# A change to a kernel

A Trainium2 kernel in raw Bass. Each change is traced through the code before it is run; then its result is given, and at the end why.

## The inputs

From the reference program:

~~~python
kernel_name = 'mk_flamingo_gated_d4_seqx_r8_059d29'
~~~

The reference program's inputs, by name, type and shape:

~~~text
x: float32 [16, 128, 128]
ctx_1024: float32 [16, 128, 128]
mask_BxS2_bk0: bool [16, 128]
mask_BxSxS2_ik1: int32 [16, 128, 128]
g_xattn: float32 [4]
g_ffn: float32 [4]
L0_xattn_wq: float32 [128, 128]
L0_xattn_wk: float32 [128, 128]
L0_xattn_wv: float32 [128, 128]
L0_xattn_wo: float32 [128, 128]
L0_ffn_router_w: float32 [8, 128]
L0_ffn_router_b: float32 [8]
L0_ffn_expert_w: float32 [8, 128, 128]
L0_ffn_expert_b: float32 [8, 128]
L1_xattn_Wq: float32 [1024, 128]
L1_xattn_Wk: float32 [1024, 128]
L1_xattn_Wv: float32 [1024, 128]
L1_xattn_Wu: float32 [128, 1024]
L1_xattn_bu: float32 [128]
L1_xattn_qn_w: float32 [64]
L1_xattn_qn_b: float32 [64]
L1_xattn_kn_w: float32 [64]
L1_xattn_kn_b: float32 [64]
L1_ffn_Wr: float32 [128, 8]
L1_ffn_br: float32 [8]
L1_ffn_W_up: float32 [4, 128, 341]
L1_ffn_b_up: float32 [4, 341]
L1_ffn_W_down: float32 [8, 341, 128]
L1_ffn_b_down: float32 [8, 128]
L2_xattn_Wq: float32 [128, 1024]
L2_xattn_Wkv: float32 [128, 2048]
L2_xattn_Wout: float32 [1024, 128]
L2_xattn_b_out: float32 [128]
L2_ffn_gate_w1: float32 [128, 128]
L2_ffn_gate_b1: float32 [128]
L2_ffn_gate_w2: float32 [8, 128]
L2_ffn_gate_b2: float32 [8]
L2_ffn_W1: float32 [512, 128]
L2_ffn_b1: float32 [512]
L2_ffn_W2: float32 [128, 512]
L2_ffn_b2: float32 [128]
L2_ffn_TW1: float32 [8, 512, 128]
L2_ffn_Tb1: float32 [8, 512]
L2_ffn_TW2: float32 [8, 128, 512]
L2_ffn_Tb2: float32 [8, 128]
L3_xattn_gamma: float32 [128]
L3_xattn_beta: float32 [128]
L3_ffn_Wq: float32 [128, 128]
L3_ffn_Wk: float32 [128, 128]
L3_ffn_Wv: float32 [128, 128]
L3_ffn_Wo: float32 [128, 128]
L3_ffn_bo: float32 [128]
L3_ffn_Wr: float32 [128, 8]
L3_ffn_We1: float32 [8, 128, 512]
L3_ffn_be1: float32 [8, 512]
L3_ffn_We2: float32 [8, 512, 128]
L3_ffn_be2: float32 [8, 128]
L3_ffn_ln1_g: float32 [128]
L3_ffn_ln1_b: float32 [128]
L3_ffn_ln2_g: float32 [128]
L3_ffn_ln2_b: float32 [128]
~~~

## The kernel

This version passes the check below. Parts that the changes do not touch are left out, as marked.

~~~python
from contextlib import ExitStack
import numpy as np
import concourse.bass as bass
from concourse import mybir
F32 = mybir.dt.float32
I32 = mybir.dt.int32
U32 = mybir.dt.uint32
U8 = mybir.dt.uint8
BF16 = mybir.dt.bfloat16
ALU = mybir.AluOpType
ACT = mybir.ActivationFunctionType
AX = mybir.AxisListType
B, S, D = 16, 128, 128
H = 16
# ... lines 15 to 17 left out
TOP = 4
LOG_EXP = "natural_log_exp_and_others"
def await_count(engine, semaphore, count):
    engine.wait_ge(semaphore, count)
    if not isinstance(count, int):
        engine.nop(nofuse=True)
class Item:
    def __init__(self, turn, offset, unroll, total):
        self.turn, self.offset, self.unroll = turn, offset, unroll
        self.number = turn * unroll + offset
        self.alive = not isinstance(turn, int) or 0 <= self.number < total
# ... lines 29 to 37 left out
    def slot(self, buffers):
        return self.offset % buffers
    def part(self, parts):
        return self.turn * (self.unroll // parts) + self.offset // parts, self.offset % parts
    def older_than(self, k):
        return not isinstance(self.turn, int) or self.number >= k
# ... lines 44 to 55 left out
def col(tensor, index, width=128):
    if isinstance(index, int):
        return tensor[:, index * width:(index + 1) * width]
    return tensor[:, bass.ds(index * width, width)]
class Norm:
    def __init__(self, nc, ctx, name, shared, eps=EPS):
        self.nc, self.k, self.eps = nc, shared, eps
        sem = lambda what: nc.alloc_semaphore(f"{name}_norm_{what}")
# ... lines 64 to 66 left out
        self.stats = ctx.enter_context(nc.sbuf_tensor(f"{name}_stats", [128, 2, 8], F32))
# ... lines 68 to 93 left out
    def transpose(self, pe, item, out):
        await_count(pe, self.normed, item.number + 1)
        pe.transpose(out, self.xn[:, item.slot(2), :], self.k.ident[:, :]).then_inc(self.turned, 1)
# ... lines 97 to 99 left out
def stage_input_norm(nc, k):
    with ExitStack() as ctx:
        sem = lambda what: nc.alloc_semaphore(f"in_{what}")
        stats = ctx.enter_context(nc.sbuf_tensor("in_stats", [128, B, 6], F32))
        moments = ctx.enter_context(nc.sbuf_tensor("in_moments", [128, B, 2], F32))
# ... lines 105 to 134 left out
def stage_correlation(nc, k):
    with ExitStack() as ctx:
        sem = lambda what: nc.alloc_semaphore(f"cor_{what}")
        sb = lambda what, shape, dt=F32: ctx.enter_context(nc.sbuf_tensor(f"cor_{what}", shape, dt))
# ... lines 139 to 144 left out
        copied, spectra, spectra_kept = sem("copied"), sem("spectra"), sem("spectra_kept")
# ... lines 146 to 250 left out
        rows = sb("rows", [128, B * 8])
        chain, exp_ready, shifted = sem("chain"), sem("exp_ready"), sem("shifted")
        with nc.Block(no_gpsimd_drain=True) as block:
            @block.vector
            def _(dve):
# ... lines 256 to 261 left out
                w3 = w[:, :].rearrange("p (b i) -> p b i", i=TOP)
# ... lines 263 to 282 left out
        moments, stats = sb("moments", [128, B, 2]), sb("stats", [128, B, 6])
# ... lines 284 to 286 left out
        v_bank, mix_bank, g_bank, y_bank = k.ps[0:2], k.ps[2:4], k.ps[4:6], k.ps[6:8]
# ... lines 288 to 374 left out
        last = dve.bn_aggr(moments[:, b, :], stats[:, b, :])
# ... lines 376 to 402 left out
def router_softmax(nc, k, name):
    with ExitStack() as ctx:
        top = ctx.enter_context(nc.sbuf_tensor(f"{name}_top", [128, B], F32))
        chain, shifted, exped = (nc.alloc_semaphore(f"{name}_{what}")
# ... lines 407 to 448 left out
def stage_experts_0(nc, k):
# ... lines 450 to 455 left out
        chain = nc.alloc_semaphore("e0_pick")
# ... lines 457 to 475 left out
    with ExitStack() as ctx:
        moments = ctx.enter_context(nc.sbuf_tensor("e0_moments", [128, B, 2], F32))
        add_experts_0(nc, k, moments)
        norm_pass(nc, k, "e0", moments)
def add_experts_0(nc, k, moments):
    with ExitStack() as ctx:
        sem = lambda what: nc.alloc_semaphore(f"e0_{what}")
        xs = ctx.enter_context(nc.sbuf_tensor("e0_xs", [128, 2, 2, D], F32))
        stats = ctx.enter_context(nc.sbuf_tensor("e0_stats", [128, B, 6], F32))
        staged, experts_done, summed = sem("staged"), sem("experts_done"), sem("summed")
        updated, sums_taken = sem("updated"), sem("sums_taken")
        scaled = ctx.enter_context(nc.sbuf_tensor("e0_scaled", [128, 2 * H * 64], F32))
# ... lines 488 to 547 left out
def stage_head_attention(nc, k, name, wq, wk, wv, wo, bias_row, gate, qk_norm=None, key_mask=None):
    W = 64
# ... lines 550 to 557 left out
    with ExitStack() as ctx:
        sem = lambda what: nc.alloc_semaphore(f"{name}_{what}")
        sb = lambda what, shape, dt=F32: ctx.enter_context(nc.sbuf_tensor(f"{name}_{what}", shape, dt))
        xs, cs, cv = sb("xs", [128, 2, D]), sb("cs", [128, 2, D]), sb("cv", [128, 2, D])
        qT, kD = sb("qT", [128, 2, 8 * 128]), sb("kD", [128, 2, 8, 2, 128])
        va, oT = sb("va", [128, 2, H, W + 1]), sb("oT", [128, 2, 8 * 128])
        shifted, probs, pT = sb("shifted", [128, 2, 512]), sb("probs", [128, 2, 512]), sb("pT", [128, 2, 512])
        mx, rec, on = sb("mx", [128, 2, 4]), sb("rec", [128, 2, 4]), sb("on", [128, 2, 256])
        if qk_norm is not None:
            sq, ssq, qn = sb("sq", [128, 512]), sb("ssq", [128, 2, 8]), sb("qn", [128, 2, 512])
        staged, v_staged, cleared = sem("staged"), sem("v_staged"), sem("cleared")
# ... lines 569 to 571 left out
        scored, maxed, subtracted, exped = sem("scored"), sem("maxed"), sem("subtracted"), sem("exped")
        p_turned, p_kept = sem("p_turned"), sem("p_kept")
        v_projected, v_kept, weighted = sem("v_projected"), sem("v_kept"), sem("weighted")
        inverted, o_normed, o_turned, o_kept = sem("inverted"), sem("o_normed"), sem("o_turned"), sem("o_kept")
        y_done = sem("y_done")
        norm = Norm(nc, ctx, name, k)
        score_bank, turn_bank = [k.ps[0], k.ps[1]], [k.ps[2], k.ps[3]]
        value_bank, project_bank, qkt_bank, out_bank = k.ps[4], k.ps[5], k.ps[6], k.ps[7]
# ... lines 580 to 596 left out
        def _(pe):
# ... lines 598 to 638 left out
            def scores(i):
# ... lines 640 to 643 left out
                bank = score_bank[i.slot(2)]
# ... lines 645 to 722 left out
        def _(act):
# ... lines 724 to 740 left out
            def keep_qk(i):
                m, (b, g), p = i.number, i.part(4), (i.offset // 4) % 2
                await_count(act, qk_turned if qk_norm is not None else qk_projected, m + 1)
                bank = qkt_bank if qk_norm is not None else project_bank
# ... lines 745 to 807 left out
        def _(dve):
# ... lines 809 to 819 left out
            def normalise_o(i):
                m, p = i.number, i.slot(2)
                await_count(dve, inverted, m + 1)
                if i.older_than(2):
                    await_count(dve, o_turned, m - 1)
                dve.tensor_tensor(on[:, p, :].rearrange("p (h w) -> p h w", h=4), o[:, :, 0:W],
                                  rec[:, p, :].unsqueeze(2).to_broadcast([128, 4, W]),
                                  ALU.mult).then_inc(o_normed, 1)
# ... lines 828 to 836 left out
            def maxima(i):
                await_count(dve, scored, i.number + 1)
                dve.tensor_reduce(mx[:, i.slot(2), :], score_bank[i.slot(2)][:, :].rearrange("p (h s) -> p h s", h=4),
                                  AX.X, ALU.max).then_inc(maxed, 1)
            def subtract(i):
# ... lines 842 to 845 left out
                dve.tensor_tensor(shifted[:, p, :].rearrange("p (h s) -> p h s", h=4),
                                  score_bank[p][:, :].rearrange("p (h s) -> p h s", h=4),
                                  mx[:, p, :].unsqueeze(2).to_broadcast([128, 4, S]),
                                  ALU.subtract).then_inc(subtracted, 1)
# ... lines 850 to 871 left out
def batch_of(item):
    return Item(item.turn, item.offset // 4, item.unroll // 4, B)
def centre_projections(act, k, halves, means, meaned):
    W, HEADS = 64, 2 * H
# ... lines 876 to 898 left out
def choose_tokens(nc, k, early):
# ... lines 900 to 903 left out
    with ExitStack() as ctx:
        sem = lambda what: nc.alloc_semaphore(f"choice_{what}")
        sb = lambda what, shape, dt=F32: ctx.enter_context(nc.sbuf_tensor(f"choice_{what}", shape, dt))
        floor, cand = sb("floor", [128, E], I32), sb("cand", [128, TRIED + 1, E], I32)
        above = sb("above", [128, B, TRIED, E], BF16)
        ones_bf = sb("ones", [128, 128], BF16)
# ... lines 910 to 914 left out
        chain, compared, counted, split, ranked = (sem("chain"), sem("compared"), sem("counted"), sem("split"),
                                                   sem("ranked"))
        with nc.Block(no_gpsimd_drain=True) as block:
            @block.vector
            def _(dve):
# ... lines 920 to 953 left out
                for reach in (1, 2, 4, 8):
                    dve.wait_ge(chain, done)
                    dve.tensor_tensor(sums[:, 1 - p, 1 + reach:, :], sums[:, p, 1 + reach:, :],
                                      sums[:, p, 1:B + 1 - reach, :], ALU.add).then_inc(chain, 1)
# ... lines 958 to 960 left out
                dve.tensor_tensor(rank[:, :, :], sums[:, p, 0:B, :],
                                  k.ps[3][:, 0:B * E].rearrange("p (b e) -> p b e", e=E), ALU.add).then_inc(chain, 1)
                dve.tensor_reduce(left[:, :], k.ps[1][:, 0:B * E].rearrange("p (b e) -> p e b", e=E), AX.X,
                                  ALU.add).then_inc(chain, 1)
                dve.wait_ge(chain, done + 2)
                dve.tensor_scalar(left[:, :], left[:, :], -1.0, float(CAP), ALU.mult, ALU.add).then_inc(chain, 1)
# ... lines 967 to 972 left out
                dve.tensor_tensor(rank[:, :, :], rank[:, :, :], over[:, :, :], ALU.add).then_inc(chain, 1)
# ... lines 974 to 1003 left out
def expert_quads(nc, k, name, groups, blocks, per_group, up, up_bias, down, function, finish_of, wait_for,
# ... lines 1005 to 1011 left out
    with ExitStack() as ctx:
        sem = lambda what: nc.alloc_semaphore(f"{name}_{what}")
        hidden = ctx.enter_context(nc.sbuf_tensor(f"{name}_hidden", [128, 2, NB, 512], F32))
        up_done, hidden_ready, down_done, added = (sem("up_done"), sem("hidden_ready"), sem("down_done"),
                                                   sem("added"))
        finish = finish_of(ctx)
        block = ctx.enter_context(nc.Block(no_gpsimd_drain=True))
        UPS = 3 if NB == 3 else 2
        up_bank, down_bank, turn_bank = k.ps[0:UPS], k.ps[3:7], k.ps[7]
# ... lines 1021 to 1030 left out
        def _(pe):
            for w in wait_for:
                pe.wait_ge(k.loaded[w], 16)
            def body(at):
                i = at(0)
                if i.alive and not is_ready(i):
                    m, (q, g) = i.number, i.part(groups)
                    for f, rows in enumerate(blocks):
# ... lines 1039 to 1041 left out
                        bank = up_bank_of(i, f)
# ... lines 1043 to 1045 left out
                if i.alive:
# ... lines 1047 to 1050 left out
                    for j in range(4):
                        if i.older_than(1):
                            await_count(pe, added, m * ADDS - ADDS + (j + 1) * per_group)
# ... lines 1054 to 1074 left out
        def _(dve):
            def body(at):
                i = at(1)
                if i.alive:
                    m, (q, g) = i.number, i.part(groups)
                    for j in range(4):
                        await_count(dve, down_done, m * 4 + j + 1)
                        total = col(k.XN, 4 * q + j)
                        for e in range(per_group):
                            n = m * ADDS + j * per_group + e
                            if e:
                                await_count(dve, added, n)
                            elif i.older_than(1):
                                await_count(dve, added, n - ADDS + per_group)
                            dve.scalar_tensor_tensor(
                                out=total, in0=down_bank[j][:, e * D:(e + 1) * D],
                                scalar=gate_column(k, 4 * q + j, g * per_group + e), in1=total,
                                op0=ALU.mult, op1=ALU.add).then_inc(added, 1)
                finish.vector(dve, batch_at(at), turn_bank, added, ADDS * groups)
            sweep(dve, 4 * groups, groups, finish.depth * pace + FINISH, body)
class UpdateFinish:
    depth = 0
    def __init__(self, nc, ctx, k, name, moments, gate):
        self.k, self.moments, self.gate = k, moments, gate
        sem = lambda what: nc.alloc_semaphore(f"{name}_{what}")
        self.updated, self.summed, self.spread, self.noted = sem("updated"), sem("summed"), sem("spread"), sem("noted")
        self.stats = ctx.enter_context(nc.sbuf_tensor(f"{name}_stats", [128, 8], F32))
# ... lines 1102 to 1105 left out
    def vector(self, dve, batch, bank, added, per_quad):
# ... lines 1107 to 1111 left out
        await_count(dve, added, q * per_quad + per_quad)
        dve.scalar_tensor_tensor(out=x, in0=col(self.k.XN, n), scalar=self.k.tg[:, self.gate:self.gate + 1], in1=x,
                                 op0=ALU.mult, op1=ALU.add).then_inc(self.updated, 1)
# ... lines 1115 to 1117 left out
        dve.bn_stats(self.stats[:, 0:6], x).then_inc(self.summed, 1)
        await_count(dve, self.summed, n + 1)
        dve.bn_aggr(self.stats[:, 6:8], self.stats[:, 0:6]).then_inc(self.spread, 1)
        await_count(dve, self.spread, n + 1)
        dve.tensor_copy(col(self.moments[:, :, :].rearrange("p b m -> p (b m)"), n, 2),
                        self.stats[:, 6:8]).then_inc(self.noted, 1)
def stage_experts_1(nc, k):
# ... lines 1125 to 1130 left out
    with ExitStack() as ctx:
        moments = ctx.enter_context(nc.sbuf_tensor("e1_moments", [128, B, 2], F32))
# ... lines 1133 to 1141 left out
def norm_pass(nc, k, name, moments):
    with ExitStack() as ctx:
        logged, rstd, normed, turned = (nc.alloc_semaphore(f"{name}_pass_{what}") for what in (
            "logged", "rstd", "normed", "turned"))
        block = ctx.enter_context(nc.Block(no_gpsimd_drain=True))
        bank = k.ps[0:4]
# ... lines 1148 to 1169 left out
def stage_modulated_mlp(nc, k):
    F, NM, J = 512, E + 1, 8
    R = NM * J
    CHUNKS, PER_CHUNK = 8, 4
    BANKS = CHUNKS * PER_CHUNK
    with ExitStack() as ctx:
        sem = lambda what: nc.alloc_semaphore(f"mod_{what}")
        sb = lambda what, shape, dt=F32: ctx.enter_context(nc.sbuf_tensor(f"mod_{what}", shape, dt))
# ... lines 1178 to 1187 left out
        def load_chunk(sp, n):
            rows = k.mod_weights[n * 4 * R:(n + 1) * 4 * R, :]
            sp.dma_start(slots[n % 5].rearrange("p (r f) -> p r f", r=4),
                         rows.rearrange("(r p) f -> p r f", p=R)).then_inc(loaded[n], 16)
        with nc.Block(no_gpsimd_drain=True) as block:
# ... lines 1193 to 1213 left out
            def _(act):
# ... lines 1215 to 1227 left out
                act.activation(column_bias[:, :], k.ps[5][:, 0:4 * B], ACT.Copy).then_inc(biases_kept, 1)
# ... lines 1229 to 1243 left out
        stats, moments = sb("stats", [128, 2, 8]), sb("moments", [128, B, 2])
# ... lines 1245 to 1256 left out
        with nc.Block(no_gpsimd_drain=True) as block:
# ... lines 1258 to 1315 left out
            def _(act):
                for n in range(0, BANKS, 2):
                    act.wait_ge(mixed, n + 1)
                    act.activation(rows_of(n), bank_of(n), ACT.Copy).then_inc(kept_act, 1)
                def keep_w2(n):
# ... lines 1321 to 1323 left out
                    act.activation(w2[:, n % 2, :], k.ps[6 + n % 2][:, :], ACT.Copy).then_inc(w2_ready, 1)
# ... lines 1325 to 1341 left out
            def _(dve):
# ... lines 1343 to 1352 left out
                for n in range(B):
                    if n + 2 < B:
                        keep_w1(n + 2)
                    x, p = col(k.X, n), n % 2
                    dve.wait_ge(y_done, n + 1)
                    dve.scalar_tensor_tensor(out=x, in0=k.ps[2 + p][:, 0:128], scalar=k.tg[:, 6:7], in1=x,
                                             op0=ALU.mult, op1=ALU.add).then_inc(updated, 1)
                    dve.wait_ge(updated, n + 1)
                    dve.bn_stats(stats[:, p, 0:6], x).then_inc(summed, 1)
                    dve.wait_ge(summed, n + 1)
                    dve.bn_aggr(moments[:, n, :], stats[:, p, 0:6]).then_inc(spread, 1)
        norm_pass(nc, k, "mod", moments)
def stage_masked_attention(nc, k):
    NEG = -9e15
    with ExitStack() as ctx:
        sem = lambda what: nc.alloc_semaphore(f"single_{what}")
        sb = lambda what, shape, dt=F32: ctx.enter_context(nc.sbuf_tensor(f"single_{what}", shape, dt))
# ... lines 1370 to 1372 left out
        o, stats, x_stats = sb("o", [128, 2, 512]), sb("stats", [128, 4, 6]), sb("x_stats", [128, B, 6])
        spread, moments = sb("spread", [128, 2, 4, 2]), sb("moments", [128, B, 2])
        marked, opened, scaled, based = sem("marked"), sem("opened"), sem("scaled"), sem("based")
        summed, x_summed, updated = sem("summed"), sem("x_summed"), sem("updated")
        scored, chain, shifted, exped = sem("scored"), sem("chain"), sem("shifted"), sem("exped")
        turned, kept, weighted, varied, logged, rstd = (sem(w) for w in ("turned", "kept", "weighted", "varied",
                                                                         "logged", "rstd"))
        with nc.Block(no_gpsimd_drain=True) as block:
# ... lines 1381 to 1385 left out
            def _(pool):
                pool.wait_ge(k.loaded["mask_ik1"], 16)
                for q in range(4):
                    if q:
                        pool.wait_ge(opened, 2 * q)
                    if q >= 2:
                        pool.wait_ge(shifted, q - 1)
# ... lines 1393 to 1396 left out
                    pool.tensor_scalar(open_key[:, q % 2, :], hidden_key[:, :], -1.0, 1.0, ALU.mult,
                                       ALU.add).then_inc(opened, 1)
                    if q == 1:
                        pool.wait_ge(scaled, 1)
                        for n in range(4):
                            x = k.X[:, n * 512:(n + 1) * 512].rearrange("p (b d) -> p b d", b=4)
                            pool.tensor_tensor(x, x, k.affine3(1).unsqueeze(1).to_broadcast([128, 4, D]),
                                               ALU.add).then_inc(based, 1)
            @block.tensor
            def _(pe):
                for q in range(4):
                    for j in range(4):
                        b = 4 * q + j
                        last = pe.matmul(k.ps[q][:, j * 128:(j + 1) * 128], k.XNT[:, b * 128:(b + 1) * 128],
                                         k.ctxT[:, b * 128:(b + 1) * 128], start=True, stop=True)
                    last.then_inc(scored, 1)
                for q in range(4):
# ... lines 1414 to 1416 left out
                    for j in range(4):
                        last = pe.transpose(k.ps[4 + q % 2][:, j * 128:(j + 1) * 128],
                                            probs[:, q % 2, j * 128:(j + 1) * 128], k.ident)
# ... lines 1420 to 1429 left out
            def _(act):
                act.preload_act_table_set(LOG_EXP)
                for q in range(4):
                    act.wait_ge(shifted, q + 1)
# ... lines 1434 to 1439 left out
                    act.activation(pT[:, q % 2, :], k.ps[4 + q % 2][:, :], ACT.Copy).then_inc(kept, 1)
# ... lines 1441 to 1446 left out
            def _(dve):
# ... lines 1448 to 1456 left out
                def softmax_rows(q):
                    p, l = q % 2, logits[:, q % 2, :]
                    dve.wait_ge(scored, q + 1)
# ... lines 1460 to 1464 left out
                    link(dve.tensor_tensor(l, l, fill[:, p, :], ALU.add))
                    link(dve.tensor_reduce(mx[:, p, :], four(l), AX.X, ALU.max))
                    dve.tensor_tensor(four(l), four(l), wide(mx[:, p, :]), ALU.subtract).then_inc(shifted, 1)
                def output(q):
                    p = q % 2
                    dve.wait_ge(exped, q + 1)
                    link(dve.tensor_reduce(rec[:, p, :], four(probs[:, p, :]), AX.X, ALU.add))
# ... lines 1472 to 1474 left out
                    for j in range(4):
                        dve.bn_stats(stats[:, j, :], o[:, p, j * 128:(j + 1) * 128]).then_inc(summed, 1)
                    for j in range(4):
                        dve.wait_ge(summed, 4 * q + j + 1)
                        dve.bn_aggr(spread[:, p, j, :], stats[:, j, :]).then_inc(varied, 1)
                def add(q):
                    p, x = q % 2, k.X[:, q * 512:(q + 1) * 512]
# ... lines 1482 to 1484 left out
                    for j in range(4):
                        tj = o[:, p, j * 128:(j + 1) * 128]
                        last = dve.tensor_scalar(tj, tj, spread[:, p, j, 0:1], spread[:, p, j, 1:2], ALU.subtract,
                                                 ALU.mult)
                    link(last)
                    link(dve.tensor_tensor(four(t), four(t), k.affine3(0).unsqueeze(1).to_broadcast([128, 4, D]),
                                           ALU.mult))
                    dve.wait_ge(based, q + 1)
                    dve.tensor_tensor(x, x, t, ALU.add).then_inc(updated, 1)
                    dve.wait_ge(updated, q + 1)
                    take_moments(dve, k, q, x_stats, moments, x_summed)
                dve.wait_ge(k.loaded["affine3"], 16)
                dve.tensor_scalar(k.affine3(0), k.affine3(0), k.tg[:, 3:4], None, ALU.mult)
                dve.tensor_scalar(k.affine3(1), k.affine3(1), k.tg[:, 3:4], None, ALU.mult).then_inc(scaled, 1)
                softmax_rows(0)
                softmax_rows(1)
                for q in range(4):
                    output(q)
                    if q + 2 < 4:
                        softmax_rows(q + 2)
                    if q:
                        add(q - 1)
                add(3)
        norm_pass(nc, k, "single", moments)
# ... lines 1509 to 1533 stand in the diff
            pool.memset(va[:, :, :, W:W + 1], 1.0).then_inc(cleared, 1)
            def body(at):
                i = at(PROJECT)
                if i.alive and i.offset % 4 == 0:
                    b = batch_of(i)
                    if b.older_than(2):
# ... lines 1540 to 1553 stand in the diff
            for w in ("w3", "bias3", "small3"):
                pe.wait_ge(k.loaded[w], 16)
            def body(at):
                i = at(TURN_OUT)
# ... lines 1558 to 1564 stand in the diff
                    n, p = b.number, b.slot(2)
                    await_count(pe, staged, n + 1)
                    if b.older_than(1):
                        await_count(pe, qkv_kept, n)
                    pe.matmul(project_bank[:, 0:128], k.w3[:, 0:128], xs[:, p, :], start=True, stop=True)
                    pe.matmul(project_bank[:, 128:256], k.w3[:, 128:256], xs[:, p, :], start=True, stop=True)
# ... lines 1571 to 1591 stand in the diff
                    await_count(pe, p_kept, m + 1)
                    if g == 0 and i.older_than(8):
                        await_count(pe, o_normed, b - 1)
                    for j in range(4):
                        h = 4 * g + j
                        last = pe.matmul(value_bank[p][:, h * (W + 1):(h + 1) * (W + 1)],
                                         pT[:, i.slot(2), j * 128:(j + 1) * 128], va[:, p, h, :],
                                         start=True, stop=True)
                    last.then_inc(weighted, 1)
                i = at(TURN_P)
                if i.alive:
                    m, p = i.number, i.slot(2)
                    await_count(pe, exped, m + 1)
                    if i.older_than(2):
                        await_count(pe, p_kept, m - 1)
                    for j in range(4):
                        last = pe.transpose(turn_bank[p][:, j * 128:(j + 1) * 128],
                                            probs[:, p, j * 128:(j + 1) * 128], k.ident)
                    last.then_inc(p_turned, 1)
                i = at(OUT)
# ... lines 1612 to 1619 stand in the diff
        def _(act):
            act.preload_act_table_set(LOG_EXP)
            def body(at):
                i = at(EXP)
                if i.alive:
                    m, p = i.number, i.slot(2)
                    await_count(act, subtracted, m + 1)
                    if i.older_than(2):
                        await_count(act, p_turned, m - 1)
                    act.activation(probs[:, p, :], shifted[:, p, :], ACT.Exp, scale=W ** -0.5).then_inc(exped, 1)
                i = at(KEEP_QKV)
                if i.alive and i.offset % 4 == 0:
                    b = batch_of(i)
                    n, p = b.number, b.slot(2)
# ... lines 1634 to 1640 stand in the diff
                    act.activation(qT[:, p, :], project_bank[:, 0:128], ACT.Copy)
                    act.activation(kT[:, p, :], project_bank[:, 128:256], ACT.Copy)
                    act.activation(va[:, p, :, 0:W], project_bank[:, 256:384].rearrange("p (h w) -> p h w", w=W),
                                   ACT.Copy).then_inc(qkv_kept, 1)
                i = at(NORMALISE)
                if i.alive and i.offset % 4 == 3:
                    b, v = batch_of(i), stats[:, 7:8]
                    await_count(act, spread, b.number + 1)
                    act.activation(v, v, ACT.Ln, bias=k.eps5[:, 1:2]).then_inc(logged, 1)
                    await_count(act, logged, b.number + 1)
                    act.activation(v, v, ACT.Exp, scale=-0.5).then_inc(rstd, 1)
                i = at(TURN_O)
                if i.alive and i.offset % 4 == 3:
                    b = batch_of(i)
# ... lines 1655 to 1661 stand in the diff
                    await_count(act, p_turned, m + 1)
                    if i.older_than(2):
                        await_count(act, weighted, m - 1)
                    act.activation(pT[:, p, :], turn_bank[p][:, :], ACT.Copy).then_inc(p_kept, 1)
# ... lines 1666 to 1698 stand in the diff
                    n = b.number
                    o = value_bank[b.slot(2)][:, 0:H * (W + 1)].rearrange("p (h w) -> p h w", h=H)
                    await_count(dve, weighted, 4 * n + 4)
                    dve.reciprocal(rec[:, :], o[:, :, W:W + 1].rearrange("p h w -> p (h w)")).then_inc(inverted, 1)
                    await_count(dve, inverted, n + 1)
                    if b.older_than(1):
                        await_count(dve, o_turned, n)
                    dve.tensor_tensor(on[:, :].rearrange("p (h w) -> p h w", h=H), o[:, :, 0:W],
                                      rec[:, :].unsqueeze(2).to_broadcast([128, H, W]), ALU.mult).then_inc(o_normed, 1)
                i = at(SCORE)
                if i.alive:
                    m, p = i.number, i.slot(2)
# ... lines 1711 to 1724 stand in the diff
                    dve.bn_aggr(stats[:, 6:8], stats[:, 0:6]).then_inc(spread, 1)
            sweep(dve, G, 8, TURN_OUT, body)
def choose_two(nc, k):
    with ExitStack() as ctx:
        sb = lambda what, shape: ctx.enter_context(nc.sbuf_tensor(f"two_{what}", shape, F32))
        best, first = sb("best", [128, 2, B]), sb("first", [128, B])
        hot, rest = sb("hot", [128, 2, B, E]), sb("rest", [128, B, E])
        weight = sb("weight", [128, 2, B])
        chain, shifted, exped = (nc.alloc_semaphore(f"two_{w}") for w in ("chain", "shifted", "exped"))
        block = ctx.enter_context(nc.Block(no_gpsimd_drain=True))
        wide = [128, B, E]
        @block.vector
        def _(dve):
            links = [0]
            def link(instruction):
                links[0] += 1
                instruction.then_inc(chain, 1)
                dve.wait_ge(chain, links[0])
            def pick(n, source):
                link(dve.tensor_reduce(best[:, n, :], source, AX.X, ALU.max))
                link(dve.tensor_tensor(hot[:, n], source, best[:, n, :].unsqueeze(2).to_broadcast(wide), ALU.is_equal))
                link(dve.tensor_tensor(hot[:, n], hot[:, n], k.down8.unsqueeze(1).to_broadcast(wide), ALU.mult))
                link(dve.tensor_reduce(first[:, :], hot[:, n], AX.X, ALU.max))
# ... lines 1748 to 1750 left out
            link(dve.scalar_tensor_tensor(out=rest[:, :, :], in0=hot[:, 0], scalar=-2.0, in1=k.logits[:, :, :],
                                          op0=ALU.mult, op1=ALU.add))
            pick(1, rest[:, :, :])
            link(dve.tensor_tensor(weight[:, 0, :], best[:, 0, :], best[:, 0, :], ALU.subtract))
            dve.tensor_tensor(weight[:, 1, :], best[:, 1, :], best[:, 0, :], ALU.subtract).then_inc(shifted, 1)
            dve.wait_ge(exped, 1)
            link(dve.tensor_tensor(first[:, :], weight[:, 0, :], weight[:, 1, :], ALU.add))
# ... lines 1758 to 1761 left out
            dve.tensor_tensor(k.gate[:, :, :], hot[:, 0], hot[:, 1], ALU.add)
        @block.scalar
        def _(act):
            act.wait_ge(shifted, 1)
            act.activation(weight[:, :, :], weight[:, :, :], ACT.Exp).then_inc(exped, 1)
class SumFinish:
    depth = 0
    def __init__(self, nc, ctx, k, moments):
        self.k, self.moments = k, moments
        sem = lambda what: nc.alloc_semaphore(f"last_{what}")
        self.joined, self.summed, self.spread, self.noted = sem("joined"), sem("summed"), sem("spread"), sem("noted")
        self.stats = ctx.enter_context(nc.sbuf_tensor("last_stats", [128, 8], F32))
    def tensor(self, pe, batch, bank):
# ... lines 1775 to 1777 left out
    def vector(self, dve, batch, bank, added, per_quad):
# ... lines 1779 to 1781 left out
        n, (q, _) = b.number, b.part(4)
        total = col(self.k.XN, n)
        await_count(dve, added, q * per_quad + per_quad)
        dve.tensor_tensor(total, total, col(self.k.out1, n), ALU.add).then_inc(self.joined, 1)
# ... lines 1786 to 1788 left out
        dve.bn_stats(self.stats[:, 0:6], total).then_inc(self.summed, 1)
        await_count(dve, self.summed, n + 1)
        dve.bn_aggr(self.stats[:, 6:8], self.stats[:, 0:6]).then_inc(self.spread, 1)
        await_count(dve, self.spread, n + 1)
        dve.tensor_copy(col(self.moments[:, :, :].rearrange("p b m -> p (b m)"), n, 2),
                        self.stats[:, 6:8]).then_inc(self.noted, 1)
def stage_experts_3(nc, k):
# ... lines 1796 to 1800 left out
    with ExitStack() as ctx:
        moments = ctx.enter_context(nc.sbuf_tensor("last_moments", [128, B, 2], F32))
# ... lines 1803 to 1809 left out
        chain, logged, rstd, shifts, normed, scaled, base = (nc.alloc_semaphore(f"final_{w}") for w in (
            "chain", "logged", "rstd", "shifts", "normed", "scaled", "base"))
        stored = nc.alloc_semaphore("stored")
        ready = nc.alloc_semaphore("output_ready")
        with nc.Block(no_gpsimd_drain=True) as block:
            @block.scalar
            def _(act):
# ... lines 1817 to 1822 left out
                for b in range(B):
                    act.activation(col(k.XN, b), col(k.XN, b), ACT.Identity, scale=moments[:, b, 1:2],
                                   bias=shrunk[:, b, 0:1]).then_inc(normed, 1)
            @block.vector
            def _(dve):
                dve.wait_ge(k.loaded["affine3"], 16)
                dve.tensor_scalar(k.affine3(4), k.affine3(4), k.tg[:, 7:8], None, ALU.mult).then_inc(scaled, 1)
                dve.tensor_scalar(k.affine3(5), k.affine3(5), k.tg[:, 7:8], None, ALU.mult).then_inc(scaled, 1)
                dve.wait_ge(scaled, 2)
# ... lines 1832 to 1834 left out
                for q in range(4):
                    dve.tensor_tensor(four(k.X, q), four(k.X, q), k.affine3(5).unsqueeze(1).to_broadcast(wide),
                                      ALU.add).then_inc(base, 1)
# ... lines 1838 to 1841 left out
                for q in range(4):
                    dve.wait_ge(normed, 4 * q + 4)
                    dve.tensor_tensor(four(k.XN, q), four(k.XN, q), k.affine3(4).unsqueeze(1).to_broadcast(wide),
# ... lines 1845 to 1847 left out
                    dve.tensor_tensor(four(k.X, q), four(k.X, q), four(k.XN, q), ALU.add).then_inc(ready, 1)
            @block.sync
            def _(sp):
                for q in range(4):
                    sp.wait_ge(ready, q + 1)
                    sp.dma_start(k.out[:, q * 512:(q + 1) * 512], k.X[:, q * 512:(q + 1) * 512]).then_inc(stored, 16)
# ... lines 1854 to 1856 left out
def flamingo_layers(nc, dram, out):
    k = Shared()
    with ExitStack() as ctx:
        def sb(name, shape, dt=F32):
            return ctx.enter_context(nc.sbuf_tensor(name, shape, dt))
        def sem(name):
            return nc.alloc_semaphore(name)
        k.ps = [ctx.enter_context(nc.psum_tensor(f"bank{i}", [128, BANK], F32)) for i in range(8)]
        k.X, k.XN, k.XNT = sb("X", [128, B * D]), sb("XN", [128, B * D]), sb("XNT", [128, B * D])
# ... lines 1866 to 1868 left out
        k.ident, k.hmask, k.iota8, k.cmod = consts[:, 0:128], consts[:, 128:144], consts[:, 144:152], consts[:, 152:153]
        k.ones, k.before, k.jmask = consts[:, 153:281], consts[:, 281:409], consts[:, 409:417]
# ... lines 1871 to 1880 left out
        k.gateT, k.bias_blocks = sb("gateT", [128, S]), sb("bias_blocks", [128, B * D])
# ... lines 1882 to 1886 left out
        k.w3, k.bias3 = sb("w3", [128, 512]), sb("bias3", [1, 128])
        affine3, k.small3 = sb("affine3", [128, 6 * D]), sb("small3", [128, 168])
        k.affine3 = lambda n: affine3[:, n * D:(n + 1) * D]
        k.mask_ik1 = sb("mask_ik1", [128, B * S], I32)
        k.out1, k.out = k.ctx, out
# ... lines 1892 to 1909 left out
        for first, last in SEMAPHORE_GROUPS:
# ... lines 1911 to 1998 left out
~~~

## The check

Each version is built for the chip and then run in the instruction-level simulator with its race detector on. The run must end, and the outputs must be finite and agree with the reference within bounds. A version can fail by a data race, a semaphore race, a deadlock, NaN or inf, wrong values, a read of memory that it has not written, or a refusal by the build. The simulator fills memory that was never written with NaN and refuses most reads of bytes that still belong to an earlier tile.

## Change 1, to the kernel above

~~~diff
--- before.py
+++ after.py
@@ -1509,25 +1509,29 @@
 def stage_block_attention(nc, k):
     G, W = B * 4, 8
     PROJECT, KEEP_QKV, BLOCKS, SCORE, EXP, TURN_P, VALUES, NORM_O, TURN_O, OUT, ADD, NORMALISE, KEEP, TURN_OUT = \
-        0, 1, 4, 3, 5, 5, 6, 6, 7, 7, 7, 8, 9, 10
+        0, 1, 2, 3, 5, 5, 6, 6, 7, 7, 7, 8, 10, 11
+    AFFINE = 9
     with ExitStack() as ctx:
         sem = lambda what: nc.alloc_semaphore(f"blk_{what}")
         sb = lambda what, shape, dt=F32: ctx.enter_context(nc.sbuf_tensor(f"blk_{what}", shape, dt))
         xs, qT, kT = sb("xs", [128, 2, D]), sb("qT", [128, 2, S]), sb("kT", [128, 2, S])
-        kD, va = sb("kD", [128, 2, H, S]), sb("va", [128, 2, H, W + 1])
+        kD, va = sb("kD", [128, 2, 4, S]), sb("va", [128, 2, H, W + 1])
+        own, scaled = sb("own", [128, 4]), sb("scaled", [128, 2, D])
         shifted, probs, pT = sb("shifted", [128, 2, 512]), sb("probs", [128, 2, 512]), sb("pT", [128, 2, 512])
         mx, rec = sb("mx", [128, 2, 4]), sb("rec", [128, H])
         on, oT = sb("on", [128, D]), sb("oT", [128, D])
         r1, stats, out = sb("r1", [128, D]), sb("stats", [128, 8]), sb("out", [128, 2, D])
-        staged, cleared = sem("staged"), sem("cleared")
+        staged, cleared, own_ready = sem("staged"), sem("cleared"), sem("own_ready")
         projected, qkv_kept, k_spread = sem("projected"), sem("qkv_kept"), sem("k_spread")
         scored, maxed, subtracted, exped = sem("scored"), sem("maxed"), sem("subtracted"), sem("exped")
         p_turned, p_kept, weighted, inverted = sem("p_turned"), sem("p_kept"), sem("weighted"), sem("inverted")
         o_normed, o_turned, o_kept, y_done = sem("o_normed"), sem("o_turned"), sem("o_kept"), sem("y_done")
         added, summed, spread, logged, rstd = (sem(w) for w in ("added", "summed", "spread", "logged", "rstd"))
-        chain, out_ready, out_turned, out_kept = sem("chain"), sem("out_ready"), sem("out_turned"), sem("out_kept")
-        score_bank, turn_bank, value_bank = k.ps[0:2], k.ps[2:4], k.ps[4:6]
-        project_bank, side_bank = k.ps[6], k.ps[7]
+        chain, scaled_ready, copied = sem("chain"), sem("scaled_ready"), sem("copied")
+        out_ready, out_turned, out_kept = sem("out_ready"), sem("out_turned"), sem("out_kept")
+        score_bank, turn_bank, project_bank, side_bank = k.ps[0:4], k.ps[4:6], k.ps[6], k.ps[7]
+        turned_out, y_bank = project_bank[:, 384:512], side_bank[:, 0:128]
+        value_bank = [side_bank[:, 128 + 144 * p:128 + 144 * (p + 1)] for p in range(2)]
         block = ctx.enter_context(nc.Block(no_gpsimd_drain=True))
         @block.gpsimd
         def _(pool):
@@ -1540,14 +1544,29 @@
                         await_count(pool, projected, b.number - 1)
                     pool.tensor_copy(xs[:, b.slot(2), :], col(k.XNT, b.number)).then_inc(staged, 1)
                 i = at(BLOCKS)
-                if i.alive:
-                    (b, g), p = i.part(4), (i.offset // 4) % 2
-                    await_count(pool, qkv_kept, b + 1)
-                    if i.older_than(8):
-                        await_count(pool, scored, i.number - 7)
-                    pool.tensor_tensor(kD[:, p, 4 * g:4 * g + 4, :], kT[:, p, :].unsqueeze(1).to_broadcast([128, 4, S]),
-                                       k.hmask[:, 4 * g:4 * g + 4].unsqueeze(2).to_broadcast([128, 4, S]),
-                                       ALU.mult).then_inc(k_spread, 1)
+                if i.alive and i.offset % 4 == 0:
+                    b = batch_of(i)
+                    n, p = b.number, b.slot(2)
+                    await_count(pool, qkv_kept, n + 1)
+                    if b.older_than(2):
+                        await_count(pool, scored, 4 * n - 4)
+                    elif n == 0:
+                        pool.wait_ge(own_ready, 1)
+                    pool.tensor_tensor(kD[:, p, :, :], kT[:, p, :].unsqueeze(1).to_broadcast([128, 4, S]),
+                                       own[:, :].unsqueeze(2).to_broadcast([128, 4, S]), ALU.mult).then_inc(k_spread, 1)
+                i = at(AFFINE)
+                if i.alive and i.offset % 4 == 3:
+                    b = batch_of(i)
+                    n, p = b.number, b.slot(2)
+                    await_count(pool, scaled_ready, n + 1)
+                    if b.older_than(2):
+                        await_count(pool, out_turned, n - 1)
+                        await_count(pool, copied, n - 1)
+                    pool.tensor_tensor(out[:, p, :], scaled[:, p, :], k.affine3(2), ALU.mult).then_inc(chain, 1)
+                    await_count(pool, chain, n + 1)
+                    pool.tensor_tensor(out[:, p, :], out[:, p, :], k.affine3(3), ALU.add).then_inc(out_ready, 1)
+                    await_count(pool, out_ready, n + 1)
+                    pool.tensor_copy(col(k.out1, n), out[:, p, :]).then_inc(copied, 1)
             sweep(pool, G, 8, TURN_OUT, body)
         @block.tensor
         def _(pe):
@@ -1558,7 +1577,7 @@
                 if i.alive and i.offset % 4 == 3:
                     b = batch_of(i)
                     await_count(pe, out_ready, b.number + 1)
-                    pe.transpose(side_bank[:, 256:384], out[:, b.slot(2), :], k.ident).then_inc(out_turned, 1)
+                    pe.transpose(turned_out, out[:, b.slot(2), :], k.ident).then_inc(out_turned, 1)
                 i = at(PROJECT)
                 if i.alive and i.offset % 4 == 0:
                     b = batch_of(i)
@@ -1571,21 +1590,23 @@
                     pe.matmul(project_bank[:, 256:384], xs[:, p, :], k.w3[:, 256:384], start=True,
                               stop=True).then_inc(projected, 1)
                 i = at(SCORE)
-                if i.alive:
+                if i.alive and i.offset % 2 == 0:
                     m, (b, g), p = i.number, i.part(4), (i.offset // 4) % 2
-                    await_count(pe, k_spread, m + 1)
-                    if i.older_than(2):
-                        await_count(pe, subtracted, m - 1)
-                    pe.matmul(score_bank[i.slot(2)][:, :], qT[:, p, :],
-                              kD[:, p, 4 * g:4 * g + 4, :].rearrange("p h s -> p (h s)"), start=True,
-                              stop=True).then_inc(scored, 1)
+                    await_count(pe, k_spread, b + 1)
+                    if i.older_than(4):
+                        await_count(pe, subtracted, m - 2)
+                    for r in (g, g + 1):
+                        rows = slice(32 * r, 32 * r + 32)
+                        pe.matmul(score_bank[r][:, :], qT[rows, p, :],
+                                  kD[rows, p, :, :].rearrange("p h s -> p (h s)"), start=True,
+                                  stop=True).then_inc(scored, 1)
                 i = at(TURN_O)
                 if i.alive and i.offset % 4 == 3:
                     b = batch_of(i)
                     await_count(pe, o_normed, b.number + 1)
                     if b.older_than(1):
                         await_count(pe, out_kept, b.number)
-                    pe.transpose(side_bank[:, 0:128], on[:, :], k.ident).then_inc(o_turned, 1)
+                    pe.transpose(y_bank, on[:, :], k.ident).then_inc(o_turned, 1)
                 i = at(VALUES)
                 if i.alive:
                     m, (b, g), p = i.number, i.part(4), (i.offset // 4) % 2
@@ -1612,8 +1633,8 @@
                 if i.alive and i.offset % 4 == 3:
                     b = batch_of(i)
                     await_count(pe, o_kept, b.number + 1)
-                    pe.matmul(side_bank[:, 128:256], k.ones[0:1, :], k.bias3[0:1, :], start=True, stop=False)
-                    pe.matmul(side_bank[:, 128:256], oT[:, :], k.w3[:, 384:512], start=False,
+                    pe.matmul(y_bank, k.ones[0:1, :], k.bias3[0:1, :], start=True, stop=False)
+                    pe.matmul(y_bank, oT[:, :], k.w3[:, 384:512], start=False,
                               stop=True).then_inc(y_done, 1)
             sweep(pe, G, 8, TURN_OUT, body)
         @block.scalar
@@ -1634,7 +1655,7 @@
                     await_count(act, projected, n + 1)
                     if b.older_than(2):
                         await_count(act, scored, 4 * n - 4)
-                        await_count(act, k_spread, 4 * n - 4)
+                        await_count(act, k_spread, n - 1)
                         await_count(act, weighted, 4 * n - 4)
                     elif n == 0:
                         act.wait_ge(cleared, 1)
@@ -1655,7 +1676,7 @@
                     await_count(act, o_turned, b.number + 1)
                     if b.older_than(1):
                         await_count(act, y_done, b.number)
-                    act.activation(oT[:, :], side_bank[:, 0:128], ACT.Copy).then_inc(o_kept, 1)
+                    act.activation(oT[:, :], y_bank, ACT.Copy).then_inc(o_kept, 1)
                 i = at(TURN_P)
                 if i.alive:
                     m, p = i.number, i.slot(2)
@@ -1666,33 +1687,28 @@
             sweep(act, G, 8, TURN_OUT, body)
         @block.vector
         def _(dve):
+            dve.tensor_reduce(own[:, :], k.hmask.rearrange("p (r j) -> p j r", j=4), AX.X, ALU.add).then_inc(own_ready, 1)
             def body(at):
                 i = at(SCORE)
                 if i.alive:
                     m, p = i.number, i.slot(2)
-                    bank = score_bank[p][:, :].rearrange("p (h s) -> p h s", h=4)
-                    await_count(dve, scored, m + 1)
+                    bank = score_bank[i.offset % 4][:, :].rearrange("p (h s) -> p h s", h=4)
+                    await_count(dve, scored, m + 2 - i.offset % 2)
                     dve.tensor_reduce(mx[:, p, :], bank, AX.X, ALU.max).then_inc(maxed, 1)
                 i = at(KEEP)
                 if i.alive and i.offset % 4 == 3:
                     n = batch_of(i).number
                     await_count(dve, out_turned, n + 1)
-                    dve.tensor_scalar(col(k.XNT, n), side_bank[:, 256:384], 1.0, None, ALU.mult).then_inc(out_kept, 1)
+                    dve.tensor_scalar(col(k.XNT, n), turned_out, 1.0, None, ALU.mult).then_inc(out_kept, 1)
                 i = at(NORMALISE)
                 if i.alive and i.offset % 4 == 3:
                     b = batch_of(i)
                     n, p = b.number, b.slot(2)
                     await_count(dve, rstd, n + 1)
-                    dve.tensor_scalar(r1[:, :], r1[:, :], stats[:, 6:7], stats[:, 7:8], ALU.subtract,
-                                      ALU.mult).then_inc(chain, 1)
-                    await_count(dve, chain, 3 * n + 1)
-                    dve.tensor_tensor(r1[:, :], r1[:, :], k.affine3(2), ALU.mult).then_inc(chain, 1)
-                    await_count(dve, chain, 3 * n + 2)
                     if b.older_than(2):
-                        await_count(dve, out_turned, n - 1)
-                    dve.tensor_tensor(out[:, p, :], r1[:, :], k.affine3(3), ALU.add).then_inc(out_ready, 1)
-                    await_count(dve, out_ready, n + 1)
-                    dve.tensor_scalar(col(k.out1, n), out[:, p, :], 1.0, None, ALU.mult).then_inc(chain, 1)
+                        await_count(dve, out_ready, n - 1)
+                    dve.tensor_scalar(scaled[:, p, :], r1[:, :], stats[:, 6:7], stats[:, 7:8], ALU.subtract,
+                                      ALU.mult).then_inc(scaled_ready, 1)
                 i = at(NORM_O)
                 if i.alive and i.offset % 4 == 3:
                     b = batch_of(i)
@@ -1711,14 +1727,14 @@
                     await_count(dve, maxed, m + 1)
                     if i.older_than(2):
                         await_count(dve, exped, m - 1)
-                    dve.tensor_tensor(shifted[:, p, :].rearrange("p (h s) -> p h s", h=4), score_bank[p][:, :].rearrange("p (h s) -> p h s", h=4),
+                    dve.tensor_tensor(shifted[:, p, :].rearrange("p (h s) -> p h s", h=4), score_bank[i.offset % 4][:, :].rearrange("p (h s) -> p h s", h=4),
                                       mx[:, p, :].unsqueeze(2).to_broadcast([128, 4, S]),
                                       ALU.subtract).then_inc(subtracted, 1)
                 i = at(ADD)
                 if i.alive and i.offset % 4 == 3:
                     n = batch_of(i).number
                     await_count(dve, y_done, n + 1)
-                    dve.tensor_tensor(r1[:, :], side_bank[:, 128:256], col(k.XN, n), ALU.add).then_inc(added, 1)
+                    dve.tensor_tensor(r1[:, :], y_bank, col(k.XN, n), ALU.add).then_inc(added, 1)
                     await_count(dve, added, n + 1)
                     dve.bn_stats(stats[:, 0:6], r1[:, :]).then_inc(summed, 1)
                     await_count(dve, summed, n + 1)
~~~

### Trace

1. Hunks in order.
- Lags: BLOCKS 4→2, KEEP 9→10, TURN_OUT 10→11, new AFFINE 9. kD shrinks to four heads; `own`, `scaled` and their semaphores are new. score_bank is ps[0:4], turn_bank ps[4:6], project_bank ps[6], side_bank ps[7]. `turned_out` is ps[6] columns 384:512; `y_bank` is ps[7] 0:128; the two value areas are ps[7] 128:272 and 272:416.
- Pool: one kD product per batch; AFFINE does scale, shift and copy to out1.
- PE: TURN_OUT to `turned_out`; SCORE on even items as two 32-row matmuls; TURN_O and OUT both in `y_bank`.
- ACT: k_spread wait becomes n-1; reads `y_bank`.
- DVE: makes `own`; maxima and subtract read four score banks; NORMALISE writes `scaled`; KEEP reads `turned_out`; ADD reads `y_bank`.

2. Are the narrower scores right? `own[p, j]` sums hmask columns j, 4+j, 8+j, 12+j. With W = 8 and 16 heads, channel p belongs to head p//8, so own is 1 where (p//8)%4 = j. Rows 32r to 32r+31 hold heads 4r to 4r+3, so row group r gives exactly those four heads in `score_bank[r]`, 512 columns, one bank. The start partitions 0, 32, 64, 96 are those the Trainium skill's TensorE page allows. Row groups g and g+1 write different banks, so the row-tile rule for one bank is kept.

3. Counts for scores. Each even item increments `scored` twice, four per batch. DVE item 0 waits 2, item 1 waits 2, item 2 waits 4. PE item 4 (banks 0 and 1 again) waits `subtracted` >= 2, items 0 and 1; item 6 waits 4, items 2 and 3. A middle item 32 waits 30, which covers 28 and 29. The last pair, item 62, waits 60, covering 58 and 59. The reuse is closed by `await_count(pe, subtracted, m - 2)`.

4. kD, kT and own. Batch n reuses kD slot n%2 after `scored` >= 4n-4, which is every score through batch n-2. Batch 2 waits 4. kT is rewritten after k_spread >= n-1, now one increment per batch, so batch n-2 has been read. Batch 0 waits `own_ready`, and the reduction runs before DVE's loop. Closed.

5. The AFFINE chain on Pool. `scaled[p]` is rewritten after out_ready >= n-1, so batch n-2's first product is finished. `out[p]` is rewritten after out_turned and copied both reach n-1. Each Pool step waits for its predecessor's semaphore, so the eight cores are ordered too. All operands are in SBUF, legal for Pool. Affine rows 2 and 3 are the same bytes DVE read before; the earlier masked stage makes Pool wait `scaled` after DVE's wait on the affine3 load.

6. Could the new lags deadlock? At step 4b+13 DVE KEEP waits for PE's TURN_OUT at step 4b+14. PE's step 4b+13 needs scores whose kD was made at Pool step 4b+10, the subtraction of item 4b+8 from DVE step 4b+11, and p_kept from ACT step 4b+12. Pool's AFFINE for b is at 4b+12, fed by DVE step 4b+11. At PE step 4b+14 TURN_OUT stands before TURN_O, which needs KEEP. No cycle appears in the printed waits.

7. Accumulation in ps[7]. Values use `start=True`, which on the PSUM page clears bits over the whole bank and the written quadrants. The only open group there is the bias matmul followed directly by `pe.matmul(y_bank, oT...` with start False. TensorE matmuls keep program order and nothing lies between these two, so the sum survives.

8. Does PE write values of the next batch while DVE normalises this one, now in the same bank? VALUES for batch b+1, g=0, is at PE step 4b+10. Its own wait, `o_normed` >= b, does not cover batch b. But TURN_O of batch b runs at that same step, earlier in the body, and waits `o_normed` >= b+1. PE order therefore closes this pair.

9. Is ACT's read of `y_bank` ordered with those value matmuls? Take b = 0, step 10. PE issues `pe.transpose(y_bank, ...).then_inc(o_turned, 1)`, then VALUES item 4, four matmuls into ps[7] columns 272 onward. Item 4 waits `p_kept` >= 5; ACT gives that at step 9. ACT's `act.activation(oT[:, :], y_bank, ACT.Copy)` is at ACT step 10, waiting only for o_turned. PE does not wait o_kept until OUT, after VALUES in the body. Thus the ACT read of ps[7] and the PE writes to ps[7] follow the same transpose with nothing between them, on all four quadrants. The columns differ, but the PSUM page says collisions are by bank and quadrant, disjoint columns included.

10. The same happens after OUT. `y_done` releases DVE's `tensor_tensor(r1, y_bank, ...)`, while PE goes on to step 11 and item 5's value matmuls in ps[7]; these need p_kept 6 and nothing from `added`. A middle batch b = 8 repeats it at steps 42 and 43. For batch 15 there is no next batch, so that trip is clean. Formerly values had ps[4:6], and the side bank's users were serialised through o_kept, y_done, out_ready and out_kept.

11. ps[6] too: at step 4b+14 PE writes `turned_out`, while ACT's KEEP_QKV of batch b+3, from step 4b+13, may still read columns 0:384. PE's intervening waits reach exped at 4b+13, which ACT issues before KEEP_QKV, and p_kept from 4b+12. Neither orders the two. A second unordered bank pair.

12. Forecast: arithmetic, counts, slot reuse and progress hold. The first fault met should be ps[7], where value matmuls of batch 1 and ACT's copy of batch 0's transposed output share a bank with no order; ps[6] comes later. Byte ranges are disjoint, so a detector that looked only at bytes would let it through; the check's race class includes bank conflicts, which makes a race the likely end.

Verdict before the run: it fails with a data race (chance of passing: 27 in 100).

### Result

The version failed with a data race.

~~~text
PsumBankConflict: PSUM bank conflict (core 0): PE WRITE(bank7) and the earlier Activation READ(bank7) both use PSUM bank 7, partitions 0-31, and nothing orders them: the earlier instruction is Activation instruction #1332 and engine PE is only synchronized with Activation instructions through #1330.
Prior Instruction I-11652 : ACT Activation wait:S[blk_o_turned]>=1 out=[dt.float32@blk_oT_set:[[128, 128], [1, 128]]] in=[dt.float32@bank7_set:[[512, 128], [1, 128]], 0, 1, 0] func=ActivationFunctionType.Copy  update:S[blk_o_kept]++1
Current Instruction I-11079 :  PE Matmult wait:S[blk_p_kept]>=5 out=[dt.float32@bank7_set+272:[[512, 128], [1, 9]]] in=[dt.float32@blk_va_set+144:[[288, 128], [1, 9]], dt.float32@blk_pT_set:[[1024, 128], [1, 128]]] start_tensor_calc=True stop_tensor_calc=True tile_size=(128, 128) tile_position=(0, 0) 
~~~

## Trying a fix

Step 9 found this fault. `blk_p_kept` >= 5 marks batch 1's first value matmul, at bank7 column 272. The prior entry is ACT's `y_bank` copy, Activation #1332; PE is synchronized only through #1330. Step 11's bank 6 pair is mended too, and Pool's unawaited last `copied`, which likely outlives the block.

~~~diff
--- before.py
+++ after.py
@@ -1530,7 +1530,7 @@
         chain, scaled_ready, copied = sem("chain"), sem("scaled_ready"), sem("copied")
         out_ready, out_turned, out_kept = sem("out_ready"), sem("out_turned"), sem("out_kept")
-        score_bank, turn_bank, project_bank, side_bank = k.ps[0:4], k.ps[4:6], k.ps[6], k.ps[7]
-        turned_out, y_bank = project_bank[:, 384:512], side_bank[:, 0:128]
-        value_bank = [side_bank[:, 128 + 144 * p:128 + 144 * (p + 1)] for p in range(2)]
+        score_bank, turn_bank, project_bank, side_bank = k.ps[0:4], [k.ps[4]] * 2, k.ps[6], k.ps[7]
+        turned_out, y_bank = side_bank[:, 256:384], side_bank[:, 0:128]
+        value_bank = [k.ps[5][:, 144 * p:144 * (p + 1)] for p in range(2)]
         block = ctx.enter_context(nc.Block(no_gpsimd_drain=True))
         @block.gpsimd
@@ -1569,4 +1569,5 @@
                     pool.tensor_copy(col(k.out1, n), out[:, p, :]).then_inc(copied, 1)
             sweep(pool, G, 8, TURN_OUT, body)
+            pool.wait_ge(copied, B)
         @block.tensor
         def _(pe):
~~~

Values alone use bank 5; TURN_O's `o_normed` wait orders them. One turn bank suffices: VALUES of item m-1 waits `p_kept` >= m before TURN_P of item m. Bank 7 is serialised by `o_kept`, `y_done`, `out_ready` and `out_kept`. The final wait counts 16 copies. No wait cycle was found, so the remaining risk is a later fault in the AFFINE chain or in left-out lines. Chance of passing: 84 in 100.

The patched version passed the check.

The pass confirms the new bank layout under the check; the patched version was not run on a chip. The patch cures the fault and gives up only the second turn bank, whose overlap PE's order of VALUES before TURN_P had already ruled out. `pool.wait_ge(copied, B)` was not run alone, so its need is unproven; it rests on a guess at how a block ends and on the order of stages in left-out lines.

## Why change 1 failed

The rule that decides is in the message and on the Trainium skill's PSUM page: two engines must not touch one bank and quadrant at once, disjoint columns included. Before the change, separate value banks kept ACT's copy away from the value matmuls. On a chip the harm comes when the accesses overlap: the page reports `PSUM_COLLISION` and mostly wrong data for the reader.

The trace in hindsight. The forecast before the first run was right, and step 9 decided it. Step 2 rests on the contents of `hmask`, which are not printed, and step 5 on the order of the stages. The patched version keeps the row-group scores and the AFFINE chain and passes, which supports both.

Step 10's DVE read of `y_bank` beside value matmuls, and step 11's `turned_out` against ACT's QKV copy, are likely faults that no run reached. The patched version has neither: the values have bank 5 to themselves, and `turned_out` is back in bank 7, away from the QKV columns.

To carry over. When a change packs several PSUM regions into one bank, list every engine that touches that bank and find the wait, or the chain of waits, that orders each pair of accesses by two different engines to one bank and quadrant, because disjoint columns do not separate them.
